# A change to a kernel

A Trainium2 kernel in raw Bass. Each change is traced through the code before it is run; then its result is given, and at the end why.

## The inputs

The reference program's inputs, by name, type and shape:

~~~text
L0_attn_x: float32 [32, 512, 256]
L0_attn_decay_logit: float32 [256]
L0_attn_W: float32 [256, 256]
L0_attn_b: float32 [256]
L0_attn_conv_w: float32 [256, 1, 5]
L0_attn_conv_b: float32 [256]
L0_ffn_Wp1: float32 [256, 128]
L0_ffn_bp1: float32 [128]
L0_ffn_Wp2: float32 [128, 8]
L0_ffn_bp2: float32 [8]
L0_ffn_W1: float32 [8, 256, 512]
L0_ffn_b1: float32 [8, 512]
L0_ffn_W2: float32 [8, 512, 256]
L0_ffn_b2: float32 [8, 256]
L0_ffn_Wo: float32 [256, 256]
L0_ffn_bo: float32 [256]
L0_c: float32 [32, 256]
L0_wmod: float32 [256, 1536]
~~~

## The kernel

This version passes the check below. Parts that the changes do not touch are left out, as marked.

~~~python
import concourse.bass as bass
from concourse import mybir
from contextlib import ExitStack
def adaln_attention_ffn_kernel(nc, x, decay_logit, W, b, conv_w, conv_b, Wp1, bp1, Wp2, bp2,
                               W1, b1, W2, b2, Wo, bo, c_in, wmod, out):
    f32 = mybir.dt.float32
    f32r = mybir.dt.float32r
    u32 = mybir.dt.uint32
    ALU = mybir.AluOpType
    ACT = mybir.ActivationFunctionType
    P = 128
    B, T, D = x.shape
    E, _, F = W1.shape
    NAV = Wp1.shape[1]
    TAPS = conv_w.shape[2]
    PAD = (TAPS - 1) // 2
    TT = T // P
    DC = D // P
    FC = F // P
    TPB = 512 // D
    HB = TT // TPB
    NX = 6
    NMOD = 6 * D // 512
    EPS = 1e-5
    OUT_SCALE = 0.3
    GATE_MIN = 0.25
    SA, CA, GA, SB, CB, GB = (DC * n for n in range(6))
    GAB = 6 * DC
    MODS = 7 * DC
# ... lines 30 to 32 left out
    U_BETA = U_B1 + FC
    UPW = U_BETA + DC
    V_DECAY, V_B, V_CONV, V_BO, V_B1 = 0, DC, 2 * DC, 3 * DC, 4 * DC
    V_B2 = V_B1 + E * FC
    V_BP1 = V_B2 + E * DC
    VECS = V_BP1 + 1
# ... lines 39 to 41 left out
    with ExitStack() as ctx:
# ... lines 43 to 46 left out
        def sem(name):
            return ctx.enter_context(nc.semaphore(name))
        ident = sb("ident", [P, P])
        ident_r = sb("ident_r", [P, P], f32r)
        vec_rows = sb("vec_rows", [VECS, P])
        vecs = sb("vecs", [P, VECS])
# ... lines 53 to 64 left out
        mods = sb("mods", [P, MODS, B])
# ... lines 66 to 71 left out
        w1_raw = sb("w1_raw", [P, 2, DC, F])
        xr = sb("xr", [P, NX, TT, D])
        st1 = sb("st1", [P, TT, 6])
        mv1 = sb("mv1", [P, TT, 2])
        ve1 = sb("ve1", [P, TT])
        nm1 = sb("nm1", [P, TT])
        rstd1 = sb("rstd1", [P, TT])
        nmr1 = sb("nmr1", [P, TT])
        st2 = sb("st2", [P, TT, 6])
        mv2 = sb("mv2", [P, TT, 2])
        ve2 = sb("ve2", [P, TT])
        nm2 = sb("nm2", [P, TT])
        rstd2 = sb("rstd2", [P, TT])
        nmr2 = sb("nmr2", [P, TT])
        xn = sb("xn", [P, TT, D])
        h = sb("h", [P, DC, T + 2 * PAD])
        S = sb("S", [P, DC, T])
        S_hi = sb("S_hi", [P, DC, T], f32r)
        S_lo = sb("S_lo", [P, DC, T], f32r)
        rT = sb("rT", [P, DC, T])
        hid = sb("hid", [P, DC, T])
        hid_hi = sb("hid_hi", [P, 2, DC, T], f32r)
        hid_lo = sb("hid_lo", [P, 2, DC, T], f32r)
        nav = sb("nav", [P, 1])
        top8 = sb("top8", [1, 8])
        sel8 = sb("sel8", [1, 2, 8], u32)
        up_w = sb("up_w", [P, 2, UPW], f32r)
        down_w = sb("down_w", [P, 2, 2, DOWN], f32r)
        gbeta = sb("gbeta", [P, DC])
# ... lines 101 to 119 stand in the diff
        TR = [bank("TR0"), bank("TR1")]
        U = [bank("U0"), bank("U1")]
        Q = [bank("Q0"), bank("Q1")]
        s_vecs = sem("s_vecs")
        s_c = sem("s_c")
        s_w = sem("s_w")
        s_wo = sem("s_wo")
# ... lines 127 to 133 stand in the diff
        s_ident_r = sem("s_ident_r")
        s_cT = sem("s_cT")
        s_vecT = sem("s_vecT")
        s_sigmoid = sem("s_sigmoid")
# ... lines 138 to 142 left out
        s_mod_mm = sem("s_mod_mm")
        s_mod_rows = sem("s_mod_rows")
        s_modT = sem("s_modT")
# ... lines 146 to 148 left out
        s_mix_w = sem("s_mix_w")
# ... lines 150 to 153 left out
        s_w2T_mm = sem("s_w2T_mm")
        s_w2T = sem("s_w2T")
        s_comb = sem("s_comb")
        s_down_hi = sem("s_down_hi")
        s_down_lo = sem("s_down_lo")
        x_loaded = [sem(f"x_loaded{k}") for k in range(NX)]
        stored = [sem("stored0"), sem("stored1")]
        up_loaded = [sem("up_loaded0"), sem("up_loaded1")]
# ... lines 162 to 164 left out
        stats1_ready = sem("stats1_ready")
        rstd1_step = sem("rstd1_step")
        norm1_ready = sem("norm1_ready")
        xn1_ready = sem("xn1_ready")
        t1_done = sem("t1_done")
        h_ready = sem("h_ready")
        S_ready = sem("S_ready")
        S_hi_ready = sem("S_hi_ready")
        S_lo_ready = sem("S_lo_ready")
        mix_done = sem("mix_done")
        conv_step = [sem("conv_step0"), sem("conv_step1")]
        conv_done = sem("conv_done")
        r1_ready = sem("r1_ready")
        t2_done = sem("t2_done")
# ... lines 179 to 181 left out
        stats2_ready = sem("stats2_ready")
        rstd2_step = sem("rstd2_step")
        norm2_ready = sem("norm2_ready")
        xn2_ready = sem("xn2_ready")
        t3_done = sem("t3_done")
        hid_ready = sem("hid_ready")
        hid_hi_ready = sem("hid_hi_ready")
        hid_lo_ready = sem("hid_lo_ready")
        r_nav = sem("r_nav")
        nav_ready = sem("nav_ready")
        r_logits = sem("r_logits")
        top_ready = sem("top_ready")
        sel_ready = sem("sel_ready")
        up_done = sem("up_done")
# ... lines 196 to 198 left out
        gbeta_ready = sem("gbeta_ready")
        down_step = sem("down_step")
        down_done = sem("down_done")
        oT_ready = sem("oT_ready")
        t4_done = sem("t4_done")
# ... lines 204 to 215 stand in the diff
            if v > 0:
                eng.wait_ge(s, v)
        def row(r):
            return 0 <= r < B
        def col(n, r):
            return mods[:, n, r:r + 1]
        def g_taken(eng, i, f):
            if f < FC - 1:
                wait(eng, down_step, (FC - 1) * (i - 1) + f + 1 if i else 0)
            else:
                wait(eng, down_done, DC * i)
        block = ctx.enter_context(nc.Block())
        @block.sync
        def _(sp):
            def load_x(r):
# ... lines 231 to 239 stand in the diff
            def rows(v, n):
                return vec_rows[v:v + n, :]
            for dst, src in [(rows(V_DECAY, DC), decay_logit.rearrange("(r p) -> r p", p=P)),
                             (rows(V_B, DC), b.rearrange("(r p) -> r p", p=P)),
                             (rows(V_CONV, DC), conv_b.rearrange("(r p) -> r p", p=P)),
                             (rows(V_BO, DC), bo.rearrange("(r p) -> r p", p=P)),
                             (rows(V_B1, E * FC), b1.rearrange("e (r p) -> (e r) p", p=P)),
                             (rows(V_B2, E * DC), b2.rearrange("e (r p) -> (e r) p", p=P)),
# ... lines 248 to 292 stand in the diff
                wait(sp, down_done, DC * (r - 1))
# ... lines 294 to 299 stand in the diff
                if row(i - 1):
                    for k in range(HB):
# ... lines 302 to 318 stand in the diff
        def _(pool):
            nc.gpsimd.memset(ident[:, :], 0.0).then_inc(s_const, 1)
            nc.gpsimd.memset(minus_half[:, :], -0.5).then_inc(s_const, 1)
            nc.gpsimd.memset(h[:, :, :], 0.0).then_inc(s_const, 1)
            pool.wait_ge(s_const, 3)
            nc.gpsimd.affine_select(out=ident[:, :], in_=ident[:, :], compare_op=ALU.not_equal, fill=1.0,
                                    base=0, pattern=[[-1, P]], channel_multiplier=1).then_inc(s_const, 1)
            def norm(r, stats_ready, used, nm, ve, rstd, nmr, step, ready):
                pool.wait_ge(stats_ready, r + 1)
                wait(pool, used, TT * r)
                nc.gpsimd.tensor_tensor(rstd[:, :], ve[:, :], minus_half[:, :], ALU.pow).then_inc(step, 1)
                pool.wait_ge(step, r + 1)
                nc.gpsimd.tensor_tensor(nmr[:, :], nm[:, :], rstd[:, :], ALU.mult).then_inc(ready, 1)
            def w1_lo(e):
                pool.wait_ge(s_w1_hi, e + 1)
                room = split_room(e)
                nc.gpsimd.tensor_tensor(room[:, UP:2 * UP], w1_raw[:, e % 2].rearrange("p c f -> p (c f)"),
                                        room[:, 0:UP].bitcast(f32), ALU.subtract).then_inc(s_w1_lo, 1)
            def g_low(i, f):
                n = FC * i + f
# ... lines 339 to 356 stand in the diff
                    for c in range(DC):
# ... lines 358 to 395 stand in the diff
                wait(act, s_split_out[e % 4], 16 * (e // 4))
                nc.scalar.copy(split_room(e)[:, 0:UP], w1_raw[:, e % 2].rearrange("p c f -> p (c f)")).then_inc(s_w1_hi, 1)
            def w2T_copy(e):
                act.wait_ge(s_w2T_mm, e + 1)
                wait(act, s_comb, 2 * (e - 1))
                if e == 6:
# ... lines 402 to 407 stand in the diff
                for k in range(2):
                    act.wait_ge(s_comb, 2 * e + k + 1)
                    nc.scalar.activation(down_tab[:, e, 0, k * 512:(k + 1) * 512], Q[k][:, :], ACT.Copy,
                                         scale=OUT_SCALE).then_inc(s_down_hi, 1)
            def gelu(i, f):
                n = FC * i + f
                act.wait_ge(up_done, n + 1)
                wait(act, g_lo_ready, n - 1)
                nc.scalar.activation(g[:, f % 2], U[f % 2][:, :], ACT.Gelu,
                                     bias=up_w[:, i % 2, U_B1 + f:U_B1 + f + 1].bitcast(f32)).then_inc(gelu_out, 1)
            def g_high(i, f):
                n = FC * i + f
                act.wait_ge(gelu_out, n + 1)
# ... lines 421 to 457 stand in the diff
                    act.wait_ge(s_fresh, 1)
# ... lines 459 to 464 stand in the diff
                    r = i + 3
                    if r == 0:
                        act.wait_ge(s_const, 4)
                        act.wait_ge(s_mods, 1)
                    for c in range(DC):
                        act.wait_ge(t1_done, DC * r + c + 1)
                        wait(act, conv_done, DC * (r - 1) + c + 1)
# ... lines 472 to 487 stand in the diff
                    for c in range(DC):
# ... lines 489 to 516 stand in the diff
            dve.wait_ge(s_sigmoid, DC)
            for c in range(DC):
                nc.vector.tensor_tensor(silu_cT[:, c], sigmoid_cT[:, c], U[0][:, c * B:(c + 1) * B], ALU.mult).then_inc(s_silu, 1)
            dve.wait_ge(s_vecT, 1)
            nc.vector.tensor_copy(vecs[:, :], U[1][:, 0:VECS]).then_inc(s_vec_cols, 1)
            dve.wait_ge(s_const, 4)
            nc.vector.tensor_copy(ident_r[:, :], ident[:, :]).then_inc(s_ident_r, 1)
            dve.wait_ge(s_vec_cols, 1)
            nc.vector.tensor_tensor(bias_bc[:, :], vecs[:, V_B:V_B + DC], vecs[:, V_CONV:V_CONV + DC], ALU.add).then_inc(s_dve, 1)
            dve.wait_ge(s_keep, 1)
            nc.vector.tensor_scalar(fresh[:, :], keep[:, :], -1.0, 1.0, ALU.mult, ALU.add).then_inc(s_fresh, 1)
            def stats1(r):
                dve.wait_ge(x_loaded[r % NX], 16 * (r // NX + 1))
                for j in range(TT):
                    nc.vector.bn_stats(st1[:, j], xr[:, r % NX, j]).then_inc(st1_step, 1)
                wait(dve, norm1_ready, r)
                dve.wait_ge(st1_step, TT * (r + 1))
                for j in range(TT):
                    ins = nc.vector.bn_aggr(mv1[:, j], st1[:, j])
                ins.then_inc(aggr1, 1)
                dve.wait_ge(aggr1, r + 1)
                nc.vector.tensor_scalar_mul(nm1[:, :], mv1[:, :, 0], -1.0)
                nc.vector.tensor_scalar_add(ve1[:, :], mv1[:, :, 1], EPS).then_inc(stats1_ready, 1)
            def mods_setup():
                dve.wait_ge(s_modT, 1)
                view = Q[1][:, 0:6 * DC * B].rearrange("p (m r) -> p m r", r=B)
                nc.vector.tensor_copy(mods[:, SA:SA + DC], view[:, SA:SA + DC])
# ... lines 544 to 564 left out
            def expert(e):
                for k in range(2):
                    dve.wait_ge(s_down_hi, 2 * e + k + 1)
                    nc.vector.scalar_tensor_tensor(out=down_tab[:, e, 1, k * 512:(k + 1) * 512], in0=Q[k][:, :], scalar=OUT_SCALE,
                                                   in1=down_tab[:, e, 0, k * 512:(k + 1) * 512].bitcast(f32),
                                                   op0=ALU.mult, op1=ALU.subtract).then_inc(s_down_lo, 1)
            def conv(r, first, last):
                for k, c in CONV_ORDER[first:last]:
                    if k == 0:
                        dve.wait_ge(mix_done, DC * r + c + 1)
                    else:
                        dve.wait_ge(conv_step[c], (TAPS - 1) * r + k)
                    ins = nc.vector.scalar_tensor_tensor(out=Y[c][:, :], in0=h[:, c, k:k + T], scalar=taps[:, c, k:k + 1],
                                                         in1=Y[c][:, :], op0=ALU.mult, op1=ALU.add)
                    ins.then_inc(conv_step[c] if k < TAPS - 1 else conv_done, 1)
            def residual1(r):
                for k in range(HB):
                    ts = slice(k * TPB, (k + 1) * TPB)
                    dve.wait_ge(t2_done, HB * r + k + 1)
                    nc.vector.tensor_tensor(xr[:, r % NX, ts], xr[:, r % NX, ts], TR[k][:, :].rearrange("p (t d) -> p t d", d=D),
                                            ALU.add).then_inc(x1_ready, 1)
                    dve.wait_ge(x1_ready, HB * r + k + 1)
                    for j in range(k * TPB, (k + 1) * TPB):
                        nc.vector.bn_stats(st2[:, j], xr[:, r % NX, j]).then_inc(st2_step, 1)
                wait(dve, norm2_ready, r)
                dve.wait_ge(st2_step, TT * (r + 1))
                for j in range(TT):
                    ins = nc.vector.bn_aggr(mv2[:, j], st2[:, j])
                ins.then_inc(aggr2, 1)
                dve.wait_ge(aggr2, r + 1)
# ... lines 595 to 604 stand in the diff
                                                 0.0, ALU.mult, ALU.add).then_inc(S_ready, 1)
                    dve.wait_ge(S_ready, DC * r + c + 1)
                    nc.vector.tensor_copy(S_hi[:, c], S[:, c]).then_inc(S_hi_ready, 1)
            def slot(i):
                if row(i + 2):
# ... lines 610 to 628 stand in the diff
                    dve.wait_ge(s_betaT, 1)
                    for c in range(DC):
                        nc.vector.tensor_scalar(beta3[:, :, c], Y[1][:, c * E:(c + 1) * E], vecs[:, V_BO + c:V_BO + c + 1], OUT_SCALE,
                                                ALU.add, ALU.mult).then_inc(s_beta3, 1)
                    dve.wait_ge(s_mixT, DC)
# ... lines 634 to 670 stand in the diff
            for c in range(DC):
                ins = nc.tensor.transpose(U[0][:, c * B:(c + 1) * B], c_nat[:, c * P:(c + 1) * P], ident[0:B, 0:B])
            ins.then_inc(s_cT, 1)
            pe.wait_ge(s_vecs, VECS_LOADED)
            nc.tensor.transpose(U[1][:, 0:VECS], vec_rows[:, :], ident[0:VECS, 0:VECS]).then_inc(s_vecT, 1)
            pe.wait_ge(s_silu, DC)
            pe.wait_ge(s_vec_cols, 1)
            pe.wait_ge(s_wmod, 16 * DC * NMOD)
            for n in range(NMOD):
                for c in range(DC):
                    ins = mm((Y[0], Y[1], Q[0])[n][0:B, :], silu_cT[:, c], wmod_sb[c][n], start=(c == 0), stop=(c == DC - 1))
                ins.then_inc(s_mod_mm, 1)
            w2_transposes(0)
            pe.wait_ge(s_mod_rows, 1)
            pe.wait_ge(s_w, 16)
            for d in range(DC):
                for e in range(DC):
                    ins = nc.tensor.transpose(Y[0][:, d * D + e * P:d * D + (e + 1) * P], w_nat[:, e, d * P:(d + 1) * P], ident[:, :])
            ins.then_inc(s_wT, 1)
            for m in range(6 * DC):
                n, at = m * P // 512, m * P % 512
                pe.wait_ge(s_mod_rows, n + 1)
                ins = nc.tensor.transpose(Q[1][:, m * B:(m + 1) * B], mod_rows[n][:, at:at + P], ident[0:B, 0:B])
            ins.then_inc(s_modT, 1)
            pe.wait_ge(s_wo, 16)
            b2_view = vecs[:, V_B2:V_B2 + E * DC].rearrange("p (e c) -> p e c", c=DC)
# ... lines 697 to 700 left out
            def expert(e):
                if e + 1 < E:
                    w2_transposes(e + 1)
                pe.wait_ge(s_w2T, DC * (e + 1))
                for k in range(2):
                    if e == 0:
                        pe.wait_ge(s_mod_rows, NMOD)
                        pe.wait_ge(s_mods, 1)
                    wait(pe, s_down_lo, 2 * (e - 1) + k + 1 if e else 0)
                    for f in range(FC // 2):
                        fk = k * FC // 2 + f
                        for c in range(DC):
                            ins = mm(Q[k][:, f * D:(f + 1) * D], w2T(e)[:, c, fk * P:(fk + 1) * P], wo[:, c],
                                     start=(c == 0), stop=(c == DC - 1))
                    ins.then_inc(s_comb, 1)
# ... lines 716 to 730 left out
            def up(i, f):
                par, n = i % 2, FC * i + f
                if f == 0:
                    pe.wait_ge(up_loaded[par], 16 * (i // 2 + 1))
                    pe.wait_ge(hid_lo_ready, DC * (i + 1))
                    if i == 0:
                        pe.wait_ge(s_w2T, DC * E)
                wait(pe, gelu_out, n - 1)
                for c in range(DC):
                    w = c * F + f * P
                    mm(U[f % 2][:, :], up_w[:, par, UP + w:UP + w + P], hid_hi[:, par, c], start=(c == 0), stop=False)
                    mm(U[f % 2][:, :], up_w[:, par, w:w + P], hid_hi[:, par, c], start=False, stop=False)
                    ins = mm(U[f % 2][:, :], up_w[:, par, w:w + P], hid_lo[:, par, c], start=False, stop=(c == DC - 1))
                ins.then_inc(up_done, 1)
            def down_hid(i):
                par = i % 2
                wait(pe, o_ready, HB * i)
                if i == 0:
                    pe.wait_ge(s_down_lo, 2 * E)
                    pe.wait_ge(s_ident_r, 1)
                for c in range(DC):
                    mm(Q[c][:, :], ident_r[:, :], hid_lo[:, par, c], start=True, stop=False)
                    mm(Q[c][:, :], ident_r[:, :], hid_hi[:, par, c], start=False, stop=False)
            def down(i, f):
                par, n = i % 2, FC * i + f
                if f == 0:
                    pe.wait_ge(down_loaded[par], 16 * (i // 2 + 1))
                pe.wait_ge(g_hi_ready, n + 1)
                for c in range(DC):
                    w = f * D + c * P
                    mm(Q[c][:, :], down_w[:, par, 1, w:w + P], g_hi[:, f], start=False, stop=False)
                    mm(Q[c][:, :], down_w[:, par, 0, w:w + P], g_hi[:, f], start=False, stop=False)
                pe.wait_ge(g_lo_ready, n + 1)
                for c in range(DC):
                    w = f * D + c * P
                    ins = mm(Q[c][:, :], down_w[:, par, 0, w:w + P], g_lo[:, f], start=False, stop=(f == FC - 1))
                    if f == FC - 1:
                        ins.then_inc(down_done, 1)
                if f < FC - 1:
                    ins.then_inc(down_step, 1)
            def to_tokens(dst, src, done):
                for k in range(HB):
                    for t in range(TPB):
                        j = k * TPB + t
# ... lines 775 to 781 stand in the diff
                            pe.wait_ge(ready, TT * r + j + 1)
                        ins = nc.tensor.transpose(TR[c][:, j * P:(j + 1) * P], xn[:, j, c * P:(c + 1) * P], ident[:, :])
                    ins.then_inc(done, 1)
# ... lines 785 to 790 stand in the diff
                        pe.wait_ge(s_small, SMALL_LOADED)
                    pe.wait_ge(hid_ready, DC * (r + 1))
                    for c in range(DC):
# ... lines 794 to 814 stand in the diff
                    down(i, 1)
                    up(i, 3)
                if row(i + 2):
                    r = i + 2
# ... lines 819 to 838 stand in the diff
        'L0_ffn_Wo', 'L0_ffn_bo', 'L0_c', 'L0_wmod']
_OUTS = [((32, 512, 256), 'float32')]
def kernel(**inputs):
# ... lines 842 to 858 left out
~~~

## The check

Each version is built for the chip and then run in the instruction-level simulator with its race detector on. The run must end, and the outputs must be finite and agree with the reference within bounds. A version can fail by a data race, a semaphore race, a deadlock, NaN or inf, wrong values, a read of memory that it has not written, or a refusal by the build. The simulator fills memory that was never written with NaN and refuses most reads of bytes that still belong to an earlier tile. The race detector takes semaphore waits and drains, with what follows from them, as order. Queue order serves between TensorE's matmuls and transposes, except in the row-tile case below; on another engine it does not order a compute instruction's write after an earlier compute instruction's read, whatever the distance. It also counts as data races, when nothing orders them, two engines on one PSUM bank and 32-partition quadrant, reads included; two matmuls from different row tiles of one tiling mode into one bank and quadrant; and two Pool instructions in which different Q7 cores both read or both write the same 16 partitions, the cores being counted from each operand's start partition. A wait on an engine's compute instruction covers its earlier compute instructions. Most reads of SBUF or PSUM bytes last written under another tensor's name are refused, padding included.

## Change 1, to the kernel above

~~~diff
--- before.py
+++ after.py
@@ -101,19 +101,22 @@
         g = sb("g", [P, 2, T])
         g_hi = sb("g_hi", [P, FC, T], f32r)
         g_lo = sb("g_lo", [P, FC, T], f32r)
-        w_nat = S[:, :, 0:D]
-        mixT = S[:, :, D:2 * D]
+        xn1 = S[:, :, :].rearrange("p c t -> p (c t)").rearrange("p (j d) -> p j d", d=D)
+        w_nat = xn[:, 0:DC]
+        mixT = xn[:, DC:2 * DC]
         def flat(n):
             return xr[:, n].rearrange("p t d -> p (t d)")
         wmod_sb = [[hid[:, 0], hid[:, 1], g[:, 0]], [g[:, 1], flat(5)[:, 0:512], flat(5)[:, 512:1024]]]
         mod_rows = [rT[0:B, 0], rT[0:B, 1], flat(2)[0:B, 0:512]]
-        w2_nat = [flat(4).rearrange("p (f d) -> p f d", d=D), flat(5).rearrange("p (f d) -> p f d", d=D)]
-        w2T_even = flat(3).rearrange("p (c f) -> p c f", f=F)
-        w2T_odd = g[:, :, :]
+        W2_AT = (3, 4, 5, 3, 4, 5, 4, 5)
+        def w2_nat(e):
+            return flat(W2_AT[e]).rearrange("p (f d) -> p f d", d=D)
+        def w2_nth(e):
+            return W2_AT[:e + 1].count(W2_AT[e])
         def w2T(e):
             if e % 2:
-                return w2T_odd
-            return w2T_even if e < 6 else w1_raw[:, 0]
+                return g[:, :, :]
+            return hid[:, :, :] if e < 6 else w1_raw[:, 0]
         def split_room(e):
             return up_w[:, e % 2, 0:2 * UP] if e % 4 < 2 else down_w[:, e % 2].rearrange("p k n -> p (k n)")
         Y = [bank("Y0"), bank("Y1")]
@@ -127,7 +130,7 @@
         s_wmod = sem("s_wmod")
         s_small = sem("s_small")
         s_w1 = [sem("s_w1a"), sem("s_w1b")]
-        s_w2 = [sem("s_w2a"), sem("s_w2b")]
+        s_w2 = {n: sem(f"s_w2_{n}") for n in (3, 4, 5)}
         s_split_out = [sem(f"s_split_out{k}") for k in range(4)]
         s_params = sem("s_params")
         s_const = sem("s_const")
@@ -204,12 +207,11 @@
         o_ready = sem("o_ready")
         VECS_LOADED = 16 * 7
         SMALL_LOADED = 16 * 4
-        CONV_HEAD = 5
-        CONV_MID = 1
+        CONV_HEAD = 4
         FIRST = -3
         CONV_ORDER = sorted(((k, c) for k in range(TAPS) for c in range(DC)), key=lambda kc: DC * kc[0] + (DC + 1) * kc[1])
-        EXPERTS_AT = {(-3, "t1"): (0, 1), (-2, "t1"): (2, 3), (-2, "t2"): (4,),
-                      (-1, "router"): (5,), (-1, "t1"): (6,), (-1, "t2"): (7,)}
+        EXPERTS_AT = {(-3, "t1"): (0, 1), (-2, "mix"): (2,), (-2, "t1"): (3,),
+                      (-1, "mix"): (4, 5), (-1, "t3"): (6,), (-1, "t1"): (7,)}
         def experts_at(i, place):
             return EXPERTS_AT.get((i, place), ())
         def wait(eng, s, v):
@@ -231,9 +233,6 @@
                 sp.dma_start(xr[:, r % NX], tok(x[r])).then_inc(x_loaded[r % NX], 16)
             def load_w1(e):
                 sp.dma_start(w1_raw[:, e % 2], W1[e].rearrange("(c p) f -> p c f", p=P)).then_inc(s_w1[e % 2], 16)
-            def load_w2(e):
-                wait(sp, s_w2T_mm, e - 1)
-                sp.dma_start(w2_nat[e % 2], W2[e].rearrange("(c p) d -> p c d", p=P)).then_inc(s_w2[e % 2], 16)
             def split_out(e):
                 sp.wait_ge(s_w1_lo, e + 1)
                 sp.dma_start(up_table[e, :, 0:2 * UP], split_room(e).bitcast(f32)).then_inc(s_split_out[e % 4], 16)
@@ -248,45 +247,36 @@
                              (rows(V_BP1, 1), bp1.rearrange("(r p) -> r p", p=P))]:
                 sp.dma_start(dst, src).then_inc(s_vecs, 16)
             load_x(0)
+            sp.dma_start(w_nat, W.rearrange("(c p) d -> p c d", p=P)).then_inc(s_w, 16)
             sp.dma_start(wo[:, :, :], Wo.rearrange("(c p) d -> p c d", p=P)).then_inc(s_wo, 16)
-            load_w2(0)
-            sp.dma_start(w_nat, W.rearrange("(c p) d -> p c d", p=P)).then_inc(s_w, 16)
             load_w1(0)
+            load_w1(1)
+            load_x(1)
             sp.dma_start(taps[:, :, :], conv_w.rearrange("(c p) o k -> p c (o k)", p=P)).then_inc(s_small, 16)
             sp.dma_start(wp1[:, :, :], Wp1.rearrange("(c p) n -> p c n", p=P)).then_inc(s_small, 16)
             sp.dma_start(wp2[:, :], Wp2).then_inc(s_small, 16)
             sp.dma_start(bp2_sb[:, :], bp2.rearrange("(o e) -> o e", o=1)).then_inc(s_small, 16)
-            load_w1(1)
-            load_x(1)
-            sp.wait_ge(s_mod_mm, NMOD)
-            load_w2(1)
             sp.wait_ge(s_vec_cols, 1)
             sp.dma_start(up_table.rearrange("e p n -> p e n")[:, :, U_B1:U_BETA],
                          vecs[:, V_B1:V_B1 + E * FC].rearrange("p (e f) -> p e f", f=FC)).then_inc(s_params, 16)
-            sp.wait_ge(s_modT, 1)
-            load_x(2)
             for e in range(E):
                 split_out(e)
                 if e + 2 < E:
                     load_w1(e + 2)
-                if e == 0:
+                if e == 1:
+                    sp.wait_ge(s_modT, 1)
+                    load_x(2)
                     sp.wait_ge(s_beta3, DC)
                     sp.dma_start(up_table.rearrange("e p n -> p e n")[:, :, U_BETA:UPW], beta3[:, :, :]).then_inc(s_params, 16)
-                if e in (1, 2, 3):
-                    load_w2(e + 1)
                 if e == 5:
-                    load_w2(5)
-            load_w2(6)
-            sp.wait_ge(s_comb, 2 * 5)
-            load_x(3)
-            load_w2(7)
+                    sp.wait_ge(s_w2T_mm, 4)
+                    load_x(3)
             def fetch(r):
                 par, half = r % 2, r // 2
                 if r == 0:
                     for k in range(4):
                         sp.wait_ge(s_split_out[k], 32)
                     sp.wait_ge(s_params, 32)
-                    sp.wait_ge(s_down_lo, 2 * E)
                 wait(sp, up_done, FC * (r - 1))
                 wait(sp, gelu_out, FC * (r - 1))
                 wait(sp, gbeta_ready, r - 1)
@@ -294,6 +284,8 @@
                 sp.wait_ge(sel_ready, r + 1)
                 e = sp.value_load(sel8[0:1, par, 0:1], min_val=0, max_val=E - 1)
                 sp.dma_start(up_w[:, par].bitcast(f32), up_table[bass.ds(e, 1)].rearrange("o p n -> p (o n)")).then_inc(up_loaded[par], 16)
+                if r == 0:
+                    sp.wait_ge(s_down_lo, 2 * E)
                 sp.dma_start(down_w[:, par].rearrange("p k n -> p (k n)").bitcast(f32),
                              down_tab[:, bass.ds(e, 1)].rearrange("p o k n -> p (o k n)").bitcast(f32)).then_inc(down_loaded[par], 16)
             for i in range(-1, B + 1):
@@ -302,17 +294,15 @@
                         sp.wait_ge(o_ready, HB * (i - 1) + k + 1)
                         ts = slice(k * TPB, (k + 1) * TPB)
                         sp.dma_start(tok(out[i - 1])[:, ts], xr[:, (i - 1) % NX, ts]).then_inc(stored[(i - 1) % 2], 16)
-                if row(i + 1):
-                    fetch(i + 1)
                 if row(i + 5):
                     r = i + 5
-                    if r == 4:
-                        sp.wait_ge(s_w2T_mm, 7)
-                    elif r == 5:
-                        sp.wait_ge(s_w2T_mm, 8)
+                    if r < NX:
+                        sp.wait_ge(s_w2T_mm, r + 3)
                     else:
                         sp.wait_ge(stored[(r - NX) % 2], 16 * HB * ((r - NX) // 2 + 1))
                     load_x(r)
+                if row(i + 1):
+                    fetch(i + 1)
             for q in stored:
                 sp.wait_ge(q, 16 * HB * B // 2)
         @block.gpsimd
@@ -339,18 +329,26 @@
                 g_taken(pool, i, f)
                 pool.wait_ge(g_hi_ready, n + 1)
                 nc.gpsimd.tensor_tensor(g_lo[:, f], g[:, f % 2], g_hi[:, f].bitcast(f32), ALU.subtract).then_inc(g_lo_ready, 1)
+            def norm1(r):
+                norm(r, stats1_ready, xn1_ready, nm1, ve1, rstd1, nmr1, rstd1_step, norm1_ready)
+            def s_low(r, c):
+                wait(pool, mix_done, DC * r)
+                pool.wait_ge(S_hi_ready, DC * r + c + 1)
+                nc.gpsimd.tensor_tensor(S_lo[:, c], S[:, c], S_hi[:, c].bitcast(f32), ALU.subtract).then_inc(S_lo_ready, 1)
             def slot(i):
-                if row(i + 3):
-                    norm(i + 3, stats1_ready, xn1_ready, nm1, ve1, rstd1, nmr1, rstd1_step, norm1_ready)
+                if row(i + 1):
+                    norm(i + 1, stats2_ready, xn2_ready, nm2, ve2, rstd2, nmr2, rstd2_step, norm2_ready)
                 if i == -3:
-                    for e in range(4):
-                        w1_lo(e)
-                if i == -2:
-                    for e in range(4, E):
-                        w1_lo(e)
+                    w1_lo(0)
+                    w1_lo(1)
+                    w1_lo(2)
                 if row(i):
                     g_low(i, 0)
                     g_low(i, 1)
+                    wait(pool, oT_ready, DC * i)
+                    pool.wait_ge(up_loaded[i % 2], 16 * (i // 2 + 1))
+                    nc.gpsimd.tensor_tensor(gbeta[:, :], up_w[:, i % 2, U_BETA:UPW].bitcast(f32), mods[:, GB:GB + DC, i],
+                                            ALU.mult).then_inc(gbeta_ready, 1)
                 if row(i + 1):
                     r = i + 1
                     wait(pool, up_done, FC * (r - 1))
@@ -358,38 +356,46 @@
                         pool.wait_ge(hid_hi_ready, DC * r + c + 1)
                         nc.gpsimd.tensor_tensor(hid_lo[:, r % 2, c], hid[:, c], hid_hi[:, r % 2, c].bitcast(f32),
                                                 ALU.subtract).then_inc(hid_lo_ready, 1)
-                if row(i):
-                    wait(pool, oT_ready, DC * i)
-                    pool.wait_ge(up_loaded[i % 2], 16 * (i // 2 + 1))
-                    nc.gpsimd.tensor_tensor(gbeta[:, :], up_w[:, i % 2, U_BETA:UPW].bitcast(f32), mods[:, GB:GB + DC, i],
-                                            ALU.mult).then_inc(gbeta_ready, 1)
+                if row(i + 4):
+                    norm1(i + 4)
+                if i == -2:
+                    w1_lo(5)
+                    w1_lo(6)
+                if row(i):
                     g_low(i, 2)
+                if row(i + 3):
+                    s_low(i + 3, 0)
+                if row(i):
                     g_low(i, 3)
-                if row(i + 2):
-                    norm(i + 2, stats2_ready, xn2_ready, nm2, ve2, rstd2, nmr2, rstd2_step, norm2_ready)
                 if row(i + 3):
-                    r = i + 3
-                    wait(pool, mix_done, DC * r)
-                    for c in range(DC):
-                        pool.wait_ge(S_hi_ready, DC * r + c + 1)
-                        nc.gpsimd.tensor_tensor(S_lo[:, c], S[:, c], S_hi[:, c].bitcast(f32), ALU.subtract).then_inc(S_lo_ready, 1)
-            for i in range(FIRST, B):
+                    s_low(i + 3, 1)
+                if i == -3:
+                    w1_lo(3)
+                    w1_lo(4)
+                if i == -2:
+                    w1_lo(7)
+            norm1(0)
+            for i in range(FIRST, B + 1):
                 slot(i)
         @block.scalar
         def _(act):
+            def load_w2(e):
+                act.dma_start(w2_nat(e), W2[e].rearrange("(c p) d -> p c d", p=P)).then_inc(s_w2[W2_AT[e]], 16)
             act.dma_start(c_nat[:, :], c_in).then_inc(s_c, 16)
             for n in range(NMOD):
                 for c in range(DC):
                     act.dma_start(wmod_sb[c][n], wmod[c * P:(c + 1) * P, n * 512:(n + 1) * 512]).then_inc(s_wmod, 16)
+            load_w2(0)
+            load_w2(1)
             act.wait_ge(s_cT, 1)
             for c in range(DC):
                 nc.scalar.activation(sigmoid_cT[:, c], U[0][:, c * B:(c + 1) * B], ACT.Sigmoid).then_inc(s_sigmoid, 1)
             act.wait_ge(s_vec_cols, 1)
             nc.scalar.activation(keep[:, :], vecs[:, V_DECAY:V_DECAY + DC], ACT.Sigmoid).then_inc(s_keep, 1)
-            def normalise(r, rstd, nmr, norm_ready, ready):
+            def normalise(r, to, rstd, nmr, norm_ready, ready):
                 act.wait_ge(norm_ready, r + 1)
                 for j in range(TT):
-                    nc.scalar.activation(xn[:, j], xr[:, r % NX, j], ACT.Identity, bias=nmr[:, j:j + 1],
+                    nc.scalar.activation(to[:, j], xr[:, r % NX, j], ACT.Identity, bias=nmr[:, j:j + 1],
                                          scale=rstd[:, j:j + 1]).then_inc(ready, 1)
             def w1_hi(e):
                 act.wait_ge(s_w1[e % 2], 16 * (e // 2 + 1))
@@ -402,6 +408,9 @@
                     act.wait_ge(s_w1_lo, 7)
                 for c in range(DC):
                     nc.scalar.copy(w2T(e)[:, c], U[c][:, :]).then_inc(s_w2T, 1)
+                nxt = [n for n in range(max(e + 1, 3), E) if W2_AT[n] == W2_AT[e]]
+                if nxt and e != 3:
+                    load_w2(nxt[0])
             def expert(e):
                 if e + 1 < E:
                     w2T_copy(e + 1)
@@ -421,37 +430,24 @@
                 g_taken(act, i, f)
                 nc.scalar.copy(g_hi[:, f], g[:, f % 2]).then_inc(g_hi_ready, 1)
             def slot(i):
-                if row(i):
-                    g_high(i, 0)
-                if row(i + 1):
-                    r = i + 1
-                    wait(act, hid_lo_ready, DC * r)
+                if row(i - 1):
+                    r = i - 1
+                    act.wait_ge(t2_done, HB * min(r + 3, B))
+                    act.wait_ge(gbeta_ready, r + 1)
                     for c in range(DC):
-                        act.wait_ge(t3_done, DC * r + c + 1)
-                        nc.scalar.activation(hid[:, c], TR[c][:, :], ACT.Identity, bias=col(SB + c, r),
-                                             scale=col(CB + c, r)).then_inc(hid_ready, 1)
-                if row(i):
-                    gelu(i, 1)
-                    g_high(i, 1)
-                if row(i + 1):
-                    r = i + 1
-                    act.wait_ge(r_nav, r + 1)
-                    nc.scalar.activation(nav[:, :], TR[0][:, 0:1], ACT.Gelu, bias=vecs[:, V_BP1:V_BP1 + 1]).then_inc(nav_ready, 1)
-                    wait(act, up_done, FC * (r - 1))
-                    for c in range(DC):
-                        act.wait_ge(hid_ready, DC * r + c + 1)
-                        nc.scalar.copy(hid_hi[:, r % 2, c], hid[:, c]).then_inc(hid_hi_ready, 1)
-                for e in experts_at(i, "router"):
-                    expert(e)
+                        act.wait_ge(down_done, DC * r + c + 1)
+                        nc.scalar.activation(rT[:, c], Q[c][:, :], ACT.Identity, bias=gbeta[:, c:c + 1],
+                                             scale=col(GB + c, r)).then_inc(oT_ready, 1)
                 if row(i + 3):
                     r = i + 3
-                    wait(act, t3_done, DC * (r - 1))
-                    normalise(r, rstd1, nmr1, norm1_ready, xn1_ready)
+                    wait(act, S_lo_ready, DC * r)
+                    normalise(r, xn1, rstd1, nmr1, norm1_ready, xn1_ready)
                 if i == -3:
                     w1_hi(0)
                     for n in range(NMOD):
                         act.wait_ge(s_mod_mm, n + 1)
                         nc.scalar.copy(mod_rows[n], (Y[0], Y[1], Q[0])[n][0:B, :]).then_inc(s_mod_rows, 1)
+                    load_w2(2)
                     w1_hi(1)
                     w2T_copy(0)
                     act.wait_ge(s_wT, 1)
@@ -459,6 +455,42 @@
                     for c in range(DC):
                         nc.scalar.activation(mixT[:, c], Y[0][:, c * D:(c + 1) * D], ACT.Copy,
                                              scale=fresh[:, c:c + 1]).then_inc(s_mixT, 1)
+                    w1_hi(2)
+                mix_experts = experts_at(i, "mix")
+                for e in mix_experts[:1]:
+                    expert(e)
+                if i == -2:
+                    w1_hi(5)
+                if row(i + 1):
+                    r = i + 1
+                    if r == 0:
+                        act.wait_ge(s_mix_w, 2)
+                    wait(act, t3_done, DC * r)
+                    normalise(r, xn, rstd2, nmr2, norm2_ready, xn2_ready)
+                for e in mix_experts[1:]:
+                    expert(e)
+                if row(i):
+                    gelu(i, 0)
+                    g_high(i, 0)
+                    gelu(i, 1)
+                    g_high(i, 1)
+                if row(i + 1):
+                    r = i + 1
+                    wait(act, hid_lo_ready, DC * r)
+                    for c in range(DC):
+                        act.wait_ge(t3_done, DC * r + c + 1)
+                        nc.scalar.activation(hid[:, c], TR[c][:, :], ACT.Identity, bias=col(SB + c, r),
+                                             scale=col(CB + c, r)).then_inc(hid_ready, 1)
+                    wait(act, up_done, FC * (r - 1))
+                    for c in range(DC):
+                        act.wait_ge(hid_ready, DC * r + c + 1)
+                        nc.scalar.copy(hid_hi[:, r % 2, c], hid[:, c]).then_inc(hid_hi_ready, 1)
+                for e in experts_at(i, "t3"):
+                    expert(e)
+                if row(i + 1):
+                    r = i + 1
+                    act.wait_ge(r_nav, r + 1)
+                    nc.scalar.activation(nav[:, :], TR[0][:, 0:1], ACT.Gelu, bias=vecs[:, V_BP1:V_BP1 + 1]).then_inc(nav_ready, 1)
                 if row(i):
                     gelu(i, 2)
                 if row(i + 3):
@@ -472,16 +504,17 @@
                         nc.scalar.activation(h[:, c, PAD:PAD + T], TR[c][:, :], ACT.Identity, bias=col(SA + c, r),
                                              scale=col(CA + c, r)).then_inc(h_ready, 1)
                 if i == -3:
-                    w1_hi(2)
-                if i == -2:
-                    w1_hi(4)
-                    w1_hi(5)
-                for e in experts_at(i, "t1"):
-                    expert(e)
-                if i == -3:
                     w1_hi(3)
                 if i == -2:
                     w1_hi(6)
+                for e in experts_at(i, "t1"):
+                    expert(e)
+                    if i == -3 and e == 0:
+                        w1_hi(4)
+                if i == -2:
+                    w1_hi(7)
+                if row(i):
+                    g_high(i, 2)
                 if row(i + 2):
                     r = i + 2
                     wait(act, t4_done, HB * (r - 2))
@@ -489,28 +522,10 @@
                         act.wait_ge(conv_done, DC * r + c + 1)
                         nc.scalar.activation(rT[:, c], Y[c][:, :], ACT.Identity, bias=col(GAB + c, r),
                                              scale=col(GA + c, r)).then_inc(r1_ready, 1)
-                if i == -2:
-                    w1_hi(7)
-                if row(i):
-                    g_high(i, 2)
+                if row(i):
                     gelu(i, 3)
                     g_high(i, 3)
-                for e in experts_at(i, "t2"):
-                    expert(e)
-                if row(i):
-                    act.wait_ge(t2_done, HB * min(i + 3, B))
-                    act.wait_ge(gbeta_ready, i + 1)
-                    for c in range(DC):
-                        act.wait_ge(down_done, DC * i + c + 1)
-                        nc.scalar.activation(rT[:, c], Q[c][:, :], ACT.Identity, bias=gbeta[:, c:c + 1],
-                                             scale=col(GB + c, i)).then_inc(oT_ready, 1)
-                if row(i + 1):
-                    gelu(i + 1, 0)
-                if row(i + 2):
-                    r = i + 2
-                    wait(act, t1_done, DC * min(r + 2, B))
-                    normalise(r, rstd2, nmr2, norm2_ready, xn2_ready)
-            for i in range(FIRST, B):
+            for i in range(FIRST, B + 1):
                 slot(i)
         @block.vector
         def _(dve):
@@ -595,10 +610,8 @@
                 nc.vector.tensor_scalar_mul(nm2[:, :], mv2[:, :, 0], -1.0)
                 nc.vector.tensor_scalar_add(ve2[:, :], mv2[:, :, 1], EPS).then_inc(stats2_ready, 1)
             def scan(r):
-                wait(dve, S_lo_ready, DC * r)
                 wait(dve, mix_done, DC * r)
-                if r == 0:
-                    dve.wait_ge(s_mix_w, 2)
+                dve.wait_ge(t1_done, DC * (r + 1))
                 for c in range(DC):
                     dve.wait_ge(h_ready, DC * r + c + 1)
                     nc.vector.tensor_tensor_scan(S[:, c], keep[:, c:c + 1].to_broadcast([P, T]), h[:, c, PAD:PAD + T],
@@ -610,19 +623,16 @@
                     if i == -2:
                         dve.wait_ge(s_small, SMALL_LOADED)
                     conv(i + 2, 0, CONV_HEAD)
-                if row(i + 1):
-                    r = i + 1
-                    dve.wait_ge(r_logits, r + 1)
-                    nc.vector.max(top8[:, :], TR[0][0:1, 8:8 + E]).then_inc(top_ready, 1)
+                if row(i - 1):
+                    r = i - 1
+                    for k in range(HB):
+                        ts = slice(k * TPB, (k + 1) * TPB)
+                        dve.wait_ge(t4_done, HB * r + k + 1)
+                        nc.vector.tensor_tensor(xr[:, r % NX, ts], xr[:, r % NX, ts], Q[k][:, :].rearrange("p (t d) -> p t d", d=D),
+                                                ALU.add).then_inc(o_ready, 1)
                 if row(i + 2):
-                    conv(i + 2, CONV_HEAD, CONV_HEAD + CONV_MID)
-                if row(i + 1):
-                    r = i + 1
-                    dve.wait_ge(top_ready, r + 1)
-                    nc.vector.max_index(sel8[:, r % 2], top8[:, :], TR[0][0:1, 8:8 + E]).then_inc(sel_ready, 1)
-                if row(i + 2):
-                    conv(i + 2, CONV_HEAD + CONV_MID, TAPS * DC)
-                for e in experts_at(i, "router"):
+                    conv(i + 2, CONV_HEAD, TAPS * DC)
+                for e in experts_at(i, "mix"):
                     expert(e)
                 if i == -3:
                     mods_setup()
@@ -634,37 +644,34 @@
                     nc.vector.tensor_copy(mix_w[:, 0], mixT).then_inc(s_mix_w, 1)
                     dve.wait_ge(s_mix_w, 1)
                     nc.vector.tensor_tensor(mix_w[:, 1], mixT, mix_w[:, 0].bitcast(f32), ALU.subtract).then_inc(s_mix_w, 1)
-                    scan(0)
-                for e in experts_at(i, "t1")[:1]:
-                    expert(e)
                 if row(i + 4):
                     stats1(i + 4)
-                for e in experts_at(i, "t1")[1:]:
+                for e in experts_at(i, "t3"):
+                    expert(e)
+                if row(i + 1):
+                    r = i + 1
+                    dve.wait_ge(r_logits, r + 1)
+                    nc.vector.max(top8[:, :], TR[0][0:1, 8:8 + E]).then_inc(top_ready, 1)
+                    dve.wait_ge(top_ready, r + 1)
+                    nc.vector.max_index(sel8[:, r % 2], top8[:, :], TR[0][0:1, 8:8 + E]).then_inc(sel_ready, 1)
+                if row(i + 3):
+                    scan(i + 3)
+                for e in experts_at(i, "t1"):
                     expert(e)
                 if row(i + 2):
                     residual1(i + 2)
-                for e in experts_at(i, "t2"):
-                    expert(e)
-                if row(i + 3) and i > -3:
-                    scan(i + 3)
-                if row(i):
-                    for k in range(HB):
-                        ts = slice(k * TPB, (k + 1) * TPB)
-                        dve.wait_ge(t4_done, HB * i + k + 1)
-                        nc.vector.tensor_tensor(xr[:, i % NX, ts], xr[:, i % NX, ts], Q[k][:, :].rearrange("p (t d) -> p t d", d=D),
-                                                ALU.add).then_inc(o_ready, 1)
             stats1(0)
-            for i in range(FIRST, B):
+            for i in range(FIRST, B + 1):
                 slot(i)
         @block.tensor
         def _(pe):
             mm = nc.tensor.matmul
             def w2_transposes(e):
-                pe.wait_ge(s_w2[e % 2], 16 * (e // 2 + 1))
+                pe.wait_ge(s_w2[W2_AT[e]], 16 * w2_nth(e))
                 wait(pe, s_w2T, DC * e)
                 for c in range(DC):
                     for f in range(FC):
-                        ins = nc.tensor.transpose(U[c][:, f * P:(f + 1) * P], w2_nat[e % 2][:, f, c * P:(c + 1) * P], ident[:, :])
+                        ins = nc.tensor.transpose(U[c][:, f * P:(f + 1) * P], w2_nat(e)[:, f, c * P:(c + 1) * P], ident[:, :])
                 ins.then_inc(s_w2T_mm, 1)
             pe.wait_ge(s_const, 4)
             pe.wait_ge(s_c, 16)
@@ -775,7 +782,7 @@
                         for c in range(DC):
                             ins = nc.tensor.transpose(dst[k][:, t * D + c * P:t * D + (c + 1) * P], src[:, c, j * P:(j + 1) * P], ident[:, :])
                     ins.then_inc(done, 1)
-            def to_channels(r, ready, done):
+            def to_channels(r, xn, ready, done):
                 for c in range(DC):
                     for j in range(TT):
                         if c == 0:
@@ -785,6 +792,21 @@
             def slot(i):
                 if row(i + 2):
                     mix(i + 2)
+                for e in experts_at(i, "mix"):
+                    expert(e)
+                if row(i - 1):
+                    pe.wait_ge(oT_ready, DC * i)
+                    to_tokens(Q, rT, t4_done)
+                if row(i):
+                    up(i, 0)
+                    up(i, 1)
+                if row(i + 1):
+                    to_channels(i + 1, xn, xn2_ready, t3_done)
+                for e in experts_at(i, "t3"):
+                    expert(e)
+                if row(i):
+                    down_hid(i)
+                    down(i, 0)
                 if row(i + 1):
                     r = i + 1
                     if r == 0:
@@ -794,21 +816,16 @@
                         ins = mm(TR[0][:, 0:1], wp1[:, c], hid[:, c, T - 1:T], start=(c == 0), stop=(c == DC - 1))
                     ins.then_inc(r_nav, 1)
                 if row(i):
-                    down_hid(i)
+                    up(i, 2)
                 if row(i + 1):
                     r = i + 1
                     pe.wait_ge(nav_ready, r + 1)
                     mm(TR[0][0:1, 8:8 + E], nav[:, :], wp2[:, :], start=True, stop=False)
                     mm(TR[0][0:1, 8:8 + E], ident[0:1, 0:1], bp2_sb[:, :], start=False, stop=True).then_inc(r_logits, 1)
-                for e in experts_at(i, "router"):
-                    expert(e)
-                if row(i):
-                    down(i, 0)
-                    up(i, 2)
                 if row(i + 3):
                     r = i + 3
                     wait(pe, sel_ready, r - 1)
-                    to_channels(r, xn1_ready, t1_done)
+                    to_channels(r, xn1, xn1_ready, t1_done)
                 for e in experts_at(i, "t1"):
                     expert(e)
                 if row(i):
@@ -819,20 +836,10 @@
                     pe.wait_ge(h_ready, DC * min(r + 2, B))
                     pe.wait_ge(r1_ready, DC * (r + 1))
                     to_tokens(TR, rT, t2_done)
-                for e in experts_at(i, "t2"):
-                    expert(e)
                 if row(i):
                     down(i, 2)
                     down(i, 3)
-                if row(i + 1):
-                    up(i + 1, 0)
-                    up(i + 1, 1)
-                if row(i):
-                    pe.wait_ge(oT_ready, DC * (i + 1))
-                    to_tokens(Q, rT, t4_done)
-                if row(i + 2):
-                    to_channels(i + 2, xn2_ready, t3_done)
-            for i in range(FIRST, B):
+            for i in range(FIRST, B + 1):
                 slot(i)
 _INS = ['L0_attn_x', 'L0_attn_decay_logit', 'L0_attn_W', 'L0_attn_b', 'L0_attn_conv_w', 'L0_attn_conv_b',
         'L0_ffn_Wp1', 'L0_ffn_bp1', 'L0_ffn_Wp2', 'L0_ffn_bp2', 'L0_ffn_W1', 'L0_ffn_b1', 'L0_ffn_W2', 'L0_ffn_b2',
~~~

### Trace

1. Diff in order.
 - Views: `xn1` views S; `w_nat` and `mixT` move from S to `xn`; `w2_nat` goes to xr slots 3, 4, 5 by `W2_AT`; even `w2T` moves to `hid`.
 - Semaphores: `s_w2` becomes three, one per slot.
 - Constants: `CONV_HEAD` 4, no `CONV_MID`; `EXPERTS_AT` redrawn.
 - Sync: `load_w2` leaves; `load_x` waits change; `load_x` precedes `fetch`; the `s_down_lo` wait moves down.
 - Pool: norm1 one row ahead; `s_low` split; gbeta earlier; `w1_lo` spread.
 - Act: `load_w2` DMAs; row i-1's oT opens slot i; normalise gains a target.
 - DVE: router max and max_index move after all of conv; `scan` loses its `S_lo_ready` and `s_mix_w` waits and gains `t1_done`.
 - PE: slot reordered; t4 and t3 move to the front; loops run to B.

 Sizes: B=32, TT=4, DC=2, FC=4, HB=2, E=8.

2. S as `xn1`. Is S_lo of row r-1 still reading S when row r is normalised into it? `wait(act, S_lo_ready, DC * r)` closes that, and each S_lo waited on `S_hi_ready`. `scan(r)` overwrites S after `dve.wait_ge(t1_done, DC * (r + 1))`, when the transposes of xn1 are done; t1 itself follows act's S_lo wait, so the removed wait is implied. The view is 2·512 = 4·256 = 1024 elements. S_lo's own reuse keeps `mix_done`.

3. `xn` holding W and mixT. Row 0's second normalise at i=-1 has `act.wait_ge(s_mix_w, 2)`; mixT was made after `s_wT`. With the wait gone from `scan(0)`, `mix_w` is still written earlier on DVE than `S_hi_ready`, and a wait on that covers it. Closed.

4. W2 slots. wmod sits in flat(5), and `load_w2(2)` follows three `s_mod_mm` waits on Act. Reloads are e=0→3, 1→4, 2→5, 4→6, 5→7, each after `s_w2T_mm` e+1. Counts for slot 4 are 16, 32, 48 for e=1, 4, 6, matching `16 * w2_nth(e)`. x: row 3 waits for 4 (last user e=3), row 4 for 7 (e=6), row 5 for 8 (e=7). All agree.

5. `w2T` in hid and g. Copy(e) waits `s_comb` 2(e-1), so expert e-2 is done. At i=-1 Act runs expert 5, whose s_comb waits prove expert 4's read of hid, before row 0's hid is written. Copy(6) into `w1_raw[:, 0]` waits `s_w1_lo` 7. g is first used by gelu at i=0, after expert 7.

6. Start-up deadlock? Act's w1_hi order is 0,1,2,3,4,5,6,7, and Pool's w1_lo order is the same. `w1_lo(3)` stands behind `s_low(0,1)`, which needs h of row 0; Act writes h before `w1_hi(3)`. `w1_hi(6)` needs load 6, after split_out(4), after `w1_lo(4)` at the end of slot -3. Sync waits at e=5 for four transposes, reached in PE's expert(2). `s_beta3` needs only slot -3 work. No cycle appears. Experts keep the order 0 to 7 on PE, Act and DVE.

7. Steady slot. rT: oT of row i-1 waits `t2_done` through row i+1; r1 of row i+2 waits `t4_done` HB·i, through row i-1. Q: t4 waits `oT_ready` DC·i, and `down_hid(i)` waits `o_ready` HB·i. gbeta waits `oT_ready` DC·i before rewriting. U and g rings keep `n - 1`. For `sel8`, max_index of row i+1 stands after the residual of row i-1, whose t4 depends on the down load that followed `value_load`. These hold.

8. TR bank 0. In slot i its uses are t3(i+1), nav, logits at `TR[0][0:1, 8:8 + E]`, then t1(i+3), then t2(i+2). DVE reads the logits in `nc.vector.max` and `nc.vector.max_index`. Which wait makes PE hold back its next TR[0] write? For t1 it is `wait(pe, sel_ready, r - 1)` with r=i+3, so sel through row i+1. t3(i+1) itself follows residual1(i+1) through `stats2_ready`, norm2 and `xn2_ready`. Trips i=-1 and i=10 are covered: the sel wait on PE precedes t1, and t2 comes later on PE.

9. Last trips. t1 with its sel wait is under `if row(i + 3)`. At i=29, row(32) is false, so that block is skipped, while `row(i + 1)`=30 still runs the router and `row(i + 2)`=31 still runs `to_tokens(TR, rT, t2_done)`. That call is guarded by `h_ready` DC·min(33,32)=64 and `r1_ready` DC·32=64. Does either follow from row 30's max_index?
 - `h_ready` 64 comes from slot 28.
 - `r1_ready` 64 comes from Act after `conv_done` of row 31. In the old DVE order max stood after `conv(i + 2, 0, CONV_HEAD)` and max_index before the last conv part, so conv_done covered both reads. In the new order `conv(i + 2, CONV_HEAD, TAPS * DC)` completes before `max`, so conv_done no longer covers them.

10. Other paths from sel(30) to PE at i=29. `sel_ready` 31 is awaited by `fetch(30)` on Sync, whose `up_loaded` and `down_loaded` serve up(30) and down(30) in slot 30. Between logits and t2, PE has down(29,1), which waits g_hi and g_lo only, and up(29,3), which waits `gelu_out`. Pool's gbeta(29) needs row 29's load; hid_lo(30) needs hid_hi. Act's g_high uses `down_step` of row 28, and r1 uses `t4_done` HB·29, so the DVE residual of row 28 at most, which is before max. scan(32) is skipped. No path leads from max or max_index of row 30.

11. Consequence: PE transposes into TR[0], partitions 0 to 127, columns including 8 to 15, while DVE's reads of row 30's logits at partition 0 are unordered. The bytes and the bank are both shared. The Trainium skill's PSUM page says the bank is not arbitrated: a TensorE write and a VectorE read of one bank and quadrant must be separated by a semaphore. i=30 and i=31 have no t2, so only slot 29 is exposed.

12. Forecast: the start-up and steady-state orders hold, and no deadlock or unwritten read was found. The missing edge at i=29 exists on every schedule, since no chain of waits supplies it, and the detector counts it even if DVE happens to be early. Wrong expert choice for row 30 is only a possible consequence. A data race on TR0 comes first.

Verdict before the run: it fails with a data race (chance of passing: 6 in 100).

### Result

The version failed with a data race.

~~~text
PsumBankConflict: PSUM bank conflict (core 0): PE WRITE(TR0) and the earlier DVE READ(TR0) both use PSUM bank 2, partitions 0-31, and nothing orders them: the earlier instruction is DVE instruction #1299 and engine PE is only synchronized with DVE instructions through #1297.
Prior Instruction I-6767 : DVE MaxIndex wait:S[top_ready]>=31 out=[dt.uint32@sel8_set:[[16, 1], [1, 8]]] in=[dt.float32@top8_set:[[8, 1], [1, 8]], dt.float32@TR0_set+8:[[512, 1], [1, 8]]]  update:S[sel_ready]++1
Current Instruction I-11298 :  PE Matmult wait:S[r1_ready]>=64 out=[dt.float32@TR0_set:[[512, 128], [1, 128]]] in=[dt.float32@ident_set:[[128, 128], [1, 128]], dt.float32@rT_set:[[1024, 128], [1, 128]]] start_tensor_calc=True stop_tensor_calc=True is_transpose=True tile_size=(128, 128) tile_position=(0, 0) 
~~~

## Trying a fix

Steps 8 to 11 found this fault. `S[top_ready]>=31` marks row 30's `max_index`, DVE #1299; PE, waiting `r1_ready` 64, is synchronized only through #1297. The t2 call needs the router's own completion, `sel_ready` at r with r = i + 2, which is 31 at i=29.

~~~diff
--- before.py
+++ after.py
@@ -836,4 +836,5 @@
                     pe.wait_ge(h_ready, DC * min(r + 2, B))
                     pe.wait_ge(r1_ready, DC * (r + 1))
+                    wait(pe, sel_ready, r)
                     to_tokens(TR, rT, t2_done)
                 if row(i):
~~~

The wait reaches `max_index` of row 30 and, being on a later DVE instruction, also covers its `max`. For i up to 28 the t1 wait already asks for the same count, and r = 0 asks for nothing. DVE runs the router before `residual1`, and PE issues the logits before t2, so no cycle arises. Slots 30 to 32 have no t2; t3 of row 31 follows `residual1(31)`. A hidden fault in those last slots is the remaining risk. Chance of passing: 90 in 100.

The patched version passed the check.

The pass confirms that row 31's transposes into TR0 lacked only this edge in the detector's account; the patched version was not run on a chip. The patch cures the fault. Up to i=28 it repeats the count of the t1 wait, and at i=29 it gives up only the overlap of t2's start with the router's reads. By the code, moving the t1 block's `sel_ready` wait, with its count of i + 2, from under `if row(i + 3)` to under `if row(i + 2)` would also serve (not run). With no guard at all it would ask for 33 at i=31, while `sel_ready` ends at 32, and PE would wait forever.

## Why change 1 failed

Two engines on one PSUM bank and quadrant need a semaphore between them, as the checker and the Trainium skill's PSUM page have it. Before the change the last part of conv stood behind `max_index`, so `conv_done` carried the order. A chip can be harmed: that page gives a collision error with wrong reads, and the transposes overwrite the logits, so row 30 could select a wrong expert (not run).

The trace in hindsight. Step 9 decided it, by taking the first trip where the guarded `sel_ready` wait disappears; step 10 excluded other paths. Steps 9 to 11 hold, and their counts agree with the message. Step 3's "a wait on that covers it" rests on `mix`, whose lines are left out. The patched version's pass supports, for the checker, the orders of steps 2 to 7: the moved views, the start-up and the reuse of rT, Q and gbeta. The trace named no second fault, and the run showed none.

To carry over. When a reordering moves a PSUM read behind the instruction whose semaphore used to cover it, find the wait that now orders the next write to that bank, and check it on the last trips, where a guard such as `if row(i + 3)` drops it.
